# A change to a kernel

A Trainium2 kernel in Tile. Each change is traced through the code before it is run; then its result is given, and at the end why.

## The inputs

From the reference program:

~~~python
kernel_name = 'mk_seq_postln_d2_jaxref_r8_603be7'
~~~

The reference program's inputs, by name, type and shape:

~~~text
L0_attn_x: float32 [8, 512, 128]
L0_attn_Wq: float32 [128, 16, 64]
L0_attn_Wk: float32 [128, 16, 64]
L0_attn_Wv: float32 [128, 16, 64]
L0_attn_Wo: float32 [16, 64, 128]
L0_attn_proj: float32 [64, 64]
L0_attn_W1: float32 [128, 512]
L0_attn_b1: float32 [512]
L0_attn_W2: float32 [512, 128]
L0_attn_b2: float32 [128]
L0_attn_ln1_g: float32 [128]
L0_attn_ln1_b: float32 [128]
L0_attn_ln2_g: float32 [128]
L0_attn_ln2_b: float32 [128]
L0_ffn_w1: float32 [8, 128, 64]
L0_ffn_b1: float32 [8, 64]
L0_ffn_w2: float32 [8, 64, 128]
L0_ffn_b2: float32 [8, 128]
L0_ffn_centroids: float32 [8, 128]
L0_ffn_w_route: float32 [8, 128]
L1_attn_wq: float32 [128, 128]
L1_attn_bq: float32 [128]
L1_attn_wk: float32 [128, 128]
L1_attn_bk: float32 [128]
L1_attn_wv: float32 [128, 128]
L1_attn_bv: float32 [128]
L1_attn_wo: float32 [128, 128]
L1_attn_bo: float32 [128]
L1_ffn_gate_w: float32 [8, 128]
L1_ffn_gate_b: float32 [8]
L1_ffn_w1: float32 [8, 128, 176]
L1_ffn_b1: float32 [8, 176]
L1_ffn_w3: float32 [8, 128, 176]
L1_ffn_b3: float32 [8, 176]
L1_ffn_w2: float32 [8, 176, 128]
L1_ffn_b2: float32 [8, 128]
L1_ffn_sw1: float32 [128, 176]
L1_ffn_sb1: float32 [176]
L1_ffn_sw3: float32 [128, 176]
L1_ffn_sb3: float32 [176]
L1_ffn_sw2: float32 [176, 128]
L1_ffn_sb2: float32 [128]
~~~

## The kernel

This version passes the check below. Parts that the changes do not touch are left out, as marked.

~~~python
import bisect
import math
import sys
import types
from contextlib import ExitStack, contextmanager
import concourse.bass as bass
import concourse.tile as tile
from concourse import mybir
from concourse.masks import make_identity, make_upper_triangular
from concourse._compat import with_exitstack
F32 = mybir.dt.float32
HALF = mybir.dt.float32r
AF = mybir.ActivationFunctionType
ALU = mybir.AluOpType
AX = mybir.AxisListType
PSUM = bass.MemoryType.PSUM
P = 128
B, N, D = 8, 512, 128
NT = N // P
H, M = 16, 64
HM = H * M
FC = 4
E1 = 8
H2, HD2 = 16, 8
V1 = H2 // 2 * 3 * (HD2 + 1)
E2, HF2 = 8, 176
F2 = (E2 + 1) * HF2
FC2 = (F2 + P - 1) // P
HB2 = HF2 - P
TR = 2 * P
GROUPS = ((0, 1, 2, 3, 4), (5,))
SORTED = sum(len(g) for g in GROUPS)
ROWS = [TR if len(g) > 1 else P for g in GROUPS]
SLOTS = [(E2 * N * len(g) + (E2 - 1) * r + 1023) // 1024 * 1024 for g, r in zip(GROUPS, ROWS)]
W_1, W_3, W_R, W_2A, W_2B, W_B2, W_B = 0, 128, 256, 384, 512, 640, 768
NW = W_B + 4
EPS_KERN = 1e-6
SUM_LIMIT = 1e20
DN = 1.0 / math.sqrt(math.sqrt(64.0))
C_B1, C_MB1, C_BQ, C_BQR, C_BK, C_BKR, C_FB1, C_FB3 = 0, 4, 8, 9, 10, 11, 12, 12 + FC2
NCOL = 12 + 2 * FC2
R_G1, R_B1, R_G2, R_B2, R_FB2, R_BV, R_BO, R_GB = (128 * i for i in range(8))
NROW = 7 * 128 + E2
BANK, BANKS = 512, 8
KEPT_X = 4
LANES, TILE = 1 << 24, 4 * BANK
SCRATCH, KEYS_SCRATCH = 37162, 28702
SINGLES = (7, 6, 5, 4, 3, 2, 1, 0)
NEVER = 1e9
HALVES = [(p + 16) % 32 for p in range(32)]
WAITS = mybir.DependencyInfo(mybir.DependencyClass.Sync, mybir.DependencyReason.DATA)
LATER = 8
PERIOD = 40.0
URGENT = {
# ... lines 55 to 76 left out
def at_line(line):
    code = (lambda f, args, kwargs: f(*args, **kwargs)).__code__
    return types.FunctionType(code.replace(co_firstlineno=line), globals())
class Work:
    def __init__(self, engine):
        self.engine, self.calls, self.us, self.lands = engine, [], 0.0, 0.0
        self.before, self.after = set(), []
        self.tiles, self.part = set(), None
        self.outs, self.apart, self.port, self.bytes = 1, None, False, 0
class Schedule:
    HANDOVER = {"PE": 0.25, "DVE": 0.14, "ACT": 0.15, "POOL": 0.11, "SP": 0.12}
    KEPT = {"PE": 0.0, "DVE": 0.12, "ACT": 0.13, "POOL": 0.12, "SP": 0.0}
    REFILL = 0.1
    TWO_PORTS = ("tensor_tensor", "scalar_tensor_tensor", "tensor_scalar", "tensor_copy")
    RATE, DEEP = 400e3, 3.0
    EARLY = {"DVE": 0.3, "POOL": 0.15}
    NAMES = {"tensor": "PE", "vector": "DVE", "scalar": "ACT", "gpsimd": "POOL", "sync": "SP"}
    def __init__(self, tc):
        self.tc, self.works, self.seen = tc, [], {}
        self.psum, self.sizes, self.brief = None, [], []
        self.group, self.issued = None, False
        self.due = PERIOD * B
        self.ends = {}
        self.behind = None
        self.part, self.step = None, 0
        for name in self.NAMES:
            setattr(self, name, Recorder(self, name))
    def begin(self, stage, b):
        self.part, self.step = (stage, b), 0
    def banks(self, n, first, brief=True):
        if self.issued:
            return self.psum[:, first : first + n, :]
        self.sizes.append(n)
        if brief:
            self.brief.append(len(self.sizes) - 1)
        at = (len(self.sizes) - 1) * TILE
        return bass.AP(self.psum.tensor, at, [[LANES, P], [BANK, n], [1, BANK]])
    def settled(self, ap):
        if not isinstance(ap, bass.AP) or ap.space != PSUM:
            return ap
        p, at = divmod(ap.offset, LANES)
        n, at = divmod(at, TILE)
        row = BANKS * BANK
        return bass.AP(
            self.psum.tensor, p * row + self.bank[n] * BANK + at, [[row, ap.ap[0][1]], *ap.ap[1:]]
        )
    def do(self, name, what, outs, ins, us, lands=0.0, apart=None):
        if self.issued:
            return what(*outs, *ins)
        work = Work(self.NAMES[name])
        work.us, work.lands, work.outs, work.apart = us, lands, len(outs), apart
        if lands:
            work.bytes = 4 * min(math.prod(v[0].shape) for v in ((outs,) if len(ins) == 1 else (outs, ins)))
        work.calls.append((name, what, (*outs, *ins), {}, sys._getframe(1).f_lineno))
        self.add(work)
    @contextmanager
    def together(self, us=None):
        if self.issued:
            yield
            return
        self.group = Work(None)
        yield
        work, self.group = self.group, None
        if us is not None:
            work.us = us
        self.add(work)
    def record(self, name, method, args, kwargs):
        if self.issued:
            return getattr(getattr(self.tc.nc, name), method)(*args, **kwargs)
        work = self.group or Work(None)
        work.engine = self.NAMES[name]
        work.calls.append((name, method, args, kwargs, sys._getframe(2).f_lineno))
        if self.group is None:
            self.add(work)
        work.us += self.us(work.engine, method, args, kwargs, work)
        return None
    @staticmethod
    def us(engine, method, args, kwargs, work):
# ... lines 155 to 159 left out
        if engine == "PE":
            n = math.prod(args[0].shape[1:])
            if method == "transpose":
                return 0.11
            return 2 * max(0.1115, n / 1200 + 2.5e-3)
        if engine == "DVE":
            pointed = any(isinstance(a, bass.AP) and a.shape[-1] == 1 for a in args[2:])
            work.port = method in Schedule.TWO_PORTS and all(a.space != PSUM for a in aps)
            return 0.07 + n * 1.03e-3 + (0.06 if pointed or method == "reciprocal" else 0.0)
        if engine == "ACT":
            if any(a is AF.Gelu or a == AF.Gelu for a in args[2:]):
                return 4.5
            each = (kwargs.get(k) for k in ("bias", "scale"))
            return 0.07 + n * 0.83e-3 + 0.1 * sum(isinstance(a, bass.AP) for a in each)
        if method == "tensor_tensor" and args[3] == ALU.pow:
            return 1.0
        work.port = method == "tensor_tensor"
# ... lines 177 to 180 left out
    def tiling(call):
        args = call[2]
        k, m = args[1].shape[0], math.prod(args[1].shape[1:])
        return 32 if k <= 32 else 64 if k <= 64 else P, 32 if m <= 32 else 64 if m <= 64 else P
    @staticmethod
    def place(ap):
        dims = ap.ap
        if ap.space == bass.MemoryType.DRAM:
            last = ap.offset + sum(s * (n - 1) for s, n in dims)
            return ap.tensor.name, 0, 0, ap.offset, last
        row = dims[0][0]
        p, at = divmod(ap.offset, row)
        last = at + sum(s * (n - 1) for s, n in dims[1:])
        if ap.space == PSUM:
            at, last = at // BANK * BANK, last // BANK * BANK + BANK - 1
        return ap.tensor.name, p, p + dims[0][1] - 1, at, last
    def add(self, work):
        me = len(self.works)
        self.works.append(work)
        self.ends[me], work.part = self.due, self.part and (*self.part, self.step)
        if self.behind is not None:
            work.before.add(self.behind)
        for _, _, args, kwargs, _ in work.calls:
            operands = [a for a in (*args, *kwargs.values()) if isinstance(a, bass.AP)]
            for i, ap in enumerate(operands):
                apart = work.apart if ap.space == bass.MemoryType.DRAM else None
                self.depend(me, self.place(ap), i < work.outs, apart)
                if ap.space == PSUM:
                    work.tiles.add(ap.offset % LANES // TILE)
    def depend(self, me, place, writes, apart=None):
        tensor, p0, p1, e0, e1 = place
        kept = []
        for entry in self.seen.get(tensor, ()):
            who, wrote, (q0, q1, f0, f1), other = entry
            over = q0 <= p1 and p0 <= q1 and f0 <= e1 and e0 <= f1
            if apart is not None and apart == other:
                kept.append(entry)
                continue
            if over and (writes or wrote) and who != me:
                self.works[me].before.add(who)
            if not (writes and apart is None and over and p0 <= q0 and q1 <= p1 and e0 <= f0 and f1 <= e1 and who != me):
                kept.append(entry)
        kept.append((me, writes, (p0, p1, e0, e1), apart))
        self.seen[tensor] = kept
    def hold_back(self):
        users = {n: [] for n in self.brief}
        for i, w in enumerate(self.works):
            for n in w.tiles:
                if n in users:
                    users[n].append(i)
        for using in users.values():
            chain, needs = set(), set()
            for i in range(using[0], using[-1] + 1):
                before = self.works[i].before
                if i in using or before & chain:
                    if i in using:
                        needs |= before
                    chain.add(i)
            roots = [i for i in using if not self.works[i].before & chain]
            for i in roots:
                self.works[i].before |= needs - chain
    def order(self):
        self.tilings = [
            (self.tiling(w.calls[0]), self.tiling(w.calls[-1])) if w.engine == "PE" else None for w in self.works
        ]
        urgency = self.latest_alone()
        best = self.forward([
            u + URGENT.get(w.part, 0.0) + URGENT.get((w.part and w.part[0], w.engine), 0.0)
            for u, w in zip(urgency, self.works)
        ])
        self.makespan, self.starts, self.bank = best
        return [i for _, i in self.starts]
    def latest_alone(self):
        works, line, open_ = self.works, [], [len(w.before) for w in self.works]
        ready = [i for i, n in enumerate(open_) if not n]
        while ready:
            line.append(ready.pop())
            for j in works[line[-1]].after:
                open_[j] -= 1
                if not open_[j]:
                    ready.append(j)
        assert len(line) == len(works)
        latest = [0.0] * len(works)
        for i in reversed(line):
            w, end = works[i], self.ends[i]
            for j in w.after:
                end = min(end, latest[j] - self.HANDOVER[w.engine])
            latest[i] = end - max(w.us, w.bytes and 0.3 + w.bytes / self.RATE + w.lands)
        return latest
# ... lines 270 to 279 left out
        open_, at, ready = [len(w.before) for w in works], [0.0] * len(works), {e: [] for e in free}
# ... lines 281 to 372 left out
    def __init__(self, schedule, name):
        self.schedule, self.name = schedule, name
    def __getattr__(self, method):
        return lambda *args, **kwargs: self.schedule.record(self.name, method, args, kwargs)
class Ring:
    def __init__(self, places):
        self.places, self.turn = places, 0
    def next(self):
        self.turn += 1
        return self.places[(self.turn - 1) % len(self.places)]
@with_exitstack
def kernel_body(ctx: ExitStack, tc: tile.TileContext, i: dict, out: bass.AP):
    nc = Schedule(tc)
    mem = ctx.enter_context(tc.tile_pool(name="mem", bufs=1))
    psum = ctx.enter_context(tc.tile_pool(name="psum", bufs=1, space=PSUM))
    def keep(name, shape, dtype=F32):
        return mem.tile(shape, dtype, tag=name, name=name)
    def load(name, shape, src, eng=nc.sync):
        t = keep(name, shape)
        eng.dma_start(t, src)
        return t
    scratch = keep("scratch", [P, SCRATCH])
    top = {"k": 0, "r": 0, "r_early": KEYS_SCRATCH}
    def place(side, *shape):
        n = math.prod(shape)
        at = top[side]
        top[side] += n
        assert top[side] <= (KEYS_SCRATCH if side != "r_early" else SCRATCH), (side, top)
        v = scratch[:, at : at + n]
        if len(shape) == 2:
            v = v.rearrange("p (a b) -> p a b", b=shape[1])
        elif len(shape) == 3:
            v = v.rearrange("p (a b c) -> p a b c", b=shape[1], c=shape[2])
        return v
    nc.psum = psum.tile([P, BANKS, BANK], F32, tag="ps", name="ps")
    def flat(v):
        return v.rearrange("p a b -> p (a b)")
# ... lines 410 to 412 left out
    IN_TURN = [*range(KEPT_X, B), *range(KEPT_X)]
    def x_of(b):
        return x_sb[:, b % KEPT_X]
    def load_x(b):
        nc.sync.dma_start(x_of(b), x_v[b])
# ... lines 418 to 435 left out
    rows = load("rows", [P, NROW], i["rows"].partition_broadcast(P))
# ... lines 437 to 453 left out
    def by_feature(name, width, src):
        t = keep(name, [P, width])
        for g in range(4):
            rows_ = slice(32 * g, 32 * g + 32)
            nc.sync.dma_start(t[rows_], src[rows_].rearrange("(j d) n -> d j n", d=HD2))
        return t
# ... lines 460 to 485 left out
    for n, at in enumerate((R_G1, R_B1)):
# ... lines 487 to 497 left out
    def by_pair(v):
        return v[:, 0 : NT * V1].rearrange("p (t u a e) -> p t u a e", t=NT, a=3, e=HD2 + 1)
# ... lines 500 to 508 left out
    x_d = [tc.dram_tile([n, D], F32, name=f"x_d{g}") for g, n in enumerate(SLOTS)]
# ... lines 510 to 514 left out
    def tiny(lane, shape, name, bufs=2, dtype=F32):
        key = f"{lane}_{name}"
        if key not in smalls:
            smalls[key] = Ring([
                place("k", *shape[1:])[0 : shape[0]] if lane == "k" else keep(f"{key}{n}", shape, dtype)
                for n in range(bufs)
            ])
        return smalls[key].next()
    def transpose4(dst_ps, src):
        with nc.together():
            for t in range(NT):
                nc.tensor.transpose(dst_ps[:, t * P : (t + 1) * P], src[:, t, :], ident)
    def bc_heads(v):
        return v.unsqueeze(2).to_broadcast([P, H, M])
    def hm(v):
        return v.rearrange("p (h m) -> p h m", m=M)
    def keys():
# ... lines 532 to 542 left out
        def fold(dst, wT):
            xp_ps = nc.banks(2, 0)
            for a in range(2):
                with nc.together():
                    for c in range(4):
                        nc.tensor.matmul(
                            xp_ps[:, a, c * P : (c + 1) * P], wT[:, 4 * a + c, :], bd, start=True, stop=True
                        )
            nc.scalar.activation(dst, flat(xp_ps), AF.Copy, scale=DN)
        def tokens(n):
            b = IN_TURN[n]
            if n >= KEPT_X:
                load_x(b)
            xT = xTs.next()
            tp = nc.banks(1, 0)[:, 0, :]
            transpose4(tp, x_of(b))
            nc.scalar.copy(xT, tp)
            nc.sync.dma_start(xT_d[b], xT)
            nc.vector.tensor_reduce(exs[:, b : b + 1], xT, AX.X, ALU.add)
            return xT, eks.next(), tiny("k", [P, NT], "mxt")
# ... lines 563 to 658 left out
        nc.vector.tensor_reduce(nmx, cbs, AX.X, ALU.max, negate=True)
# ... lines 660 to 692 left out
    nc.part, nc.due = None, PERIOD * B
    rings = {}
    def ring(name, n, *shape, side="r"):
        rings[name] = Ring([place(side, *shape) for _ in range(n)])
# ... lines 697 to 703 left out
        ring(name, n, width, side="r_early")
# ... lines 705 to 718 left out
    def tile2(tag, name=None, bufs=None):
        return rings[tag].next()
    def psa(name, lane="b"):
        return nc.banks(2, 4) if lane == "f" else nc.banks(4, 0)
    def psb(name, lane="b", brief=True):
        return nc.banks(1, 6 if lane == "f" else 7, brief)[:, 0, :]
    def tok(v):
        return v.rearrange("p (t d) -> p t d", d=D)
    def row(at, n=D):
        return rows[:, at : at + n].unsqueeze(1).to_broadcast([P, NT, n])
    def moments(lane, src, eps):
        st = tiny(lane, [P, NT, 6], "ln_st", 1)
        mv = tiny(lane, [P, NT, 2], "ln_mv")
        for t in range(NT):
            nc.vector.bn_stats(st[:, t, :], src[:, t, :])
        for t in range(NT):
            nc.vector.bn_aggr(mv[:, t, :], st[:, t, :])
        ve = tiny(lane, [P, NT], "ln_ve")
        nc.vector.tensor_scalar(ve, mv[:, :, 1], eps, None, ALU.add)
        rs = tiny(lane, [P, NT], "ln_rs")
        nc.gpsimd.tensor_tensor(rs, ve, nhalf[:, 0:NT], ALU.pow)
        return mv[:, :, 0], rs
    def layernorm(lane, dst, src, eps):
        mean, rs = moments(lane, src, eps)
        nm = tiny(lane, [P, NT], "ln_nm")
        nc.vector.scalar_tensor_tensor(nm, mean, -1.0, rs, ALU.mult, ALU.mult)
        for t in range(NT):
            nc.scalar.activation(
                dst[:, t, :], src[:, t, :], AF.Identity, bias=nm[:, t : t + 1], scale=rs[:, t : t + 1]
            )
    def to_features(lane, src, name, tag):
        tp = psb(f"tp_{name}", lane)
        transpose4(tp, src)
        d = tile2(tag)
        nc.scalar.copy(d, tp)
        return d
    def over_experts(v, e):
        return v.unsqueeze(2).to_broadcast([P, NT, e])
    def spread(dst, rows_d, first, width):
        at = 0
        while at < dst.shape[0]:
            e = (first + at) // width
            n = min((e + 1) * width - first, dst.shape[0]) - at
            nc.sync.dma_start(dst[at : at + n, :], rows_d[e].partition_broadcast(n))
            at += n
# ... lines 764 to 943 left out
    def head_columns(h, t, second=0):
        at = t * V1 + h // 2 * 3 * (HD2 + 1) + (2 * (h % 2) - second) * (HD2 + 1)
        return slice(at, at + 32)
    def put(to, of):
        tc.nc.sync.dma_start(to, of.unsqueeze(1).to_broadcast([P, 2, N]))
    def get(to, of):
        tc.nc.sync.dma_start(to, of.rearrange("r c n -> r (c n)"))
# ... lines 951 to 986 left out
    def attention_output(dst, xb, at):
        atT = to_features("a", tok(at), "at", "a_t")
        op = psb("aop")
        with nc.together():
            for t in range(NT):
                nc.tensor.matmul(
                    op[:, t * D : (t + 1) * D], atT[:, t * P : (t + 1) * P], aw[:, 3, :], start=True, stop=True
                )
        res = tile2("a_res")
        nc.gpsimd.tensor_tensor(tok(res), xb, row(R_BO), ALU.add)
        nc.vector.tensor_tensor(res, op, res, ALU.add)
        layernorm("a", dst, tok(res), 1e-5)
# ... lines 999 to 1002 left out
        at = tile2("a_o1")
        at5 = at.rearrange("p (t k a d) -> p t k a d", k=2, a=2, d=HD2)
        def combinations(j):
            both = []
            for n, name in ((1, "kx"), (0, "qx")):
                to = quarters[name].next()
                nc.do(
                    "sync", get, (to.bitcast(F32),), (halves_d[b, n].rearrange("(r j) c n -> r j c n", j=4)[:, j],), 0.6, 2.0,
                )
                both.append(to)
            return both
# ... lines 1014 to 1037 left out
            tr = psb("tr")
# ... lines 1039 to 1067 left out
        at = tile2("a_o1")
        def scores(j, qz):
            sc = psa("sc")[:, 0:2, :]
            for a in range(2):
                half = slice(64 * a, 64 * a + 64)
                nc.tensor.matmul(sc[:, a, :], qz[half, j, :], kr[half, :], start=True, stop=True)
            nm = tiny("a", [P, 2], "nm")
            nc.vector.tensor_reduce(nm, sc, AX.X, ALU.max, negate=True)
            pr = tile2("f_eq").rearrange("p (a n) -> p a n", a=2)
            for a in range(2):
                nc.scalar.activation(pr[:, a, :], sc[:, a, :], AF.Exp, bias=nm[:, a : a + 1])
            return pr
# ... lines 1080 to 1101 left out
            tr = psb("tr")
# ... lines 1103 to 1222 left out
    def experts_weights():
        zeros = scratch[:, zeros_at : zeros_at + (E2 + 1) * P]
        nc.gpsimd.memset(zeros, 0.0)
        to = w_d.rearrange("e p c -> p e c")
        low, high = slice(64, 64 + HB2), slice(64 + HB2, P)
        def nothing(rows_, at, width):
            nc.sync.dma_start(
                to[rows_, :, at : at + width],
                zeros[rows_, 0 : (E2 + 1) * width].rearrange("p (e c) -> p e c", c=width),
            )
        for half in (0, 64):
            nothing(slice(0, P), W_R + half + HB2, 64 - HB2)
        for rows_ in (slice(0, 64), high):
            nothing(rows_, W_2B, D)
            nothing(rows_, W_B + 2, 2)
        for n, length in enumerate(SLOTS):
            for c in range(0, length, 8 * P):
                nc.sync.dma_start(
                    x_d[n][c : c + 8 * P].rearrange("(p r) d -> p (r d)", p=P), zeros[:, 0 : 8 * D]
                )
        f1, f3 = (i[n].rearrange("p (e j) -> p e j", j=HF2) for n in ("fw1", "fw3"))
# ... lines 1244 to 1252 left out
        nc.tensor.transpose(lin_ps, cols[:, C_FB1 : C_FB1 + 2 * FC2], ident)
        lin = rings["m_y"].places[0][0 : 2 * FC2, 0:P]
        nc.vector.tensor_copy(lin, lin_ps)
        nc.sync.dma_start(lin_d, lin)
        for n in range(2):
            b_ = lin_d[n * FC2 : (n + 1) * FC2].rearrange("c p -> (c p)")[0:F2].rearrange("(e j) -> j e", j=HF2)
            nc.sync.dma_start(to[:, :, W_B + n : W_B + n + 1], b_[0:P].unsqueeze(2))
            nc.sync.dma_start(to[low, :, W_B + 2 + n : W_B + 3 + n], b_[P:].unsqueeze(2))
        return load("sw", [P, NW], w_d[E2])
    nc.behind = nc.marked
# ... lines 1263 to 1267 left out
    for name, at, n in (
        ("m_gr", feed_forward_at + 3 * FC2 * P, 5), ("m_ta", KEYS_SCRATCH, 4), ("m_tb", KEYS_SCRATCH + 4 * N, 4),
    ):
        assert name != "m_gr" or at + n * N <= feed_forward_end
        rings[name] = Ring([scratch[:, at + N * k : at + N * (k + 1)] for k in range(n)])
    def side_by_side():
        for w, name in ((fw1, "fw1"), (fw3, "fw3")):
            nc.vector.memset(w[:, F2:], 0.0)
            nc.sync.dma_start(w[:, 0:F2], i[name])
        nc.sync.dma_start(fw2, i["fw2"].rearrange("c p d -> p c d"))
        nc.scalar.activation(flat(fw2), flat(fw2), AF.Copy, scale=0.5)
        nc.sync.dma_start(fw2[tail : tail + E2 + 1, FC2 - 1, :], i["fb2"])
    steps = keep("steps", [P, 5 * E2])
    steps_ps = nc.banks(1, 0)[:, 0, 0 : 5 * E2]
    nc.tensor.matmul(steps_ps, ones, above[:, 0 : 5 * E2], start=True, stop=True)
    nc.vector.tensor_copy(steps, steps_ps)
    begins, begin_tiles = {}, {}
    for n, r in sorted({(len(g), r) for g, r in zip(GROUPS, ROWS)}):
        begins[n], begin_tiles[n] = keep(f"begins{n}", [P, E2]), keep(f"begin_tiles{n}", [P, E2])
        nc.vector.tensor_scalar(begins[n], steps[:, 0:E2], float(n * N), None, ALU.mult)
        nc.vector.tensor_scalar(begin_tiles[n], steps[:, 0:E2], float(n * N // r), None, ALU.mult)
    slots = keep("slots", [P, B, 2, NT], mybir.dt.int32)
    gates = keep("gates", [P, B, 2, NT])
    for name in ("m_ua", "m_up"):
        for v in rings[name].places:
            nc.gpsimd.memset(v, 0.0)
    between = keep("between", [1, 1])
    done = {}
    def apart(kind, group, inst, behind=()):
        if (kind, group) not in done:
            for one in behind:
                for name in done.get(one, ()):
                    tc.add_manual_dep(inst.ins, name, WAITS, reason="rows come from any of them")
        done.setdefault((kind, group), []).append(inst.ins.name)
        if kind != "gather":
            key = f"{'slots' if kind == 'scatter' else 'tiles'}{group}"
            tc.declare_no_dep(
                inst.ins, group=key,
                reason="different tokens have different slots, and different tiles different rows",
            )
            tc.add_to_no_dep_group(key, inst.ins)
    def scatter(group):
        def go(rows_d, tokens_, slots_):
            tc.nc.gpsimd.memset(between, 0.0)
            inst = tc.nc.gpsimd.indirect_dma_start(
                out=rows_d, out_offset=bass.IndirectOffsetOnAxis(ap=slots_, axis=0), in_=tokens_, in_offset=None
            )
            apart("scatter", group, inst)
        return go
    def gather(group):
        def go(to, rows_d, slots_):
            inst = tc.nc.gpsimd.indirect_dma_start(
                out=to, out_offset=None, in_=rows_d, in_offset=bass.IndirectOffsetOnAxis(ap=slots_, axis=0)
            )
            apart("gather", group, inst, [("store", group)])
        return go
    def number(at, most):
        return tc.nc.values_load(
            at, engines=[mybir.EngineType.SP], min_val=0, max_val=most,
            skip_runtime_bounds_check_because="made of counts of tokens that add up to no more than the slots",
        )
    def fetch_weights(w, weights, expert):
        e = number(expert, E2 - 1)
        tc.nc.sync.dma_start(w, weights[bass.ds(e, 1)].rearrange("o p c -> (o p) c"))
    def fetch_tokens(group):
        def go(x, rows_d, first):
            r = ROWS[group]
            inst = tc.nc.sync.dma_start(x, rows_d[bass.ds(number(first, SLOTS[group] - r), r)].rearrange("(t p) d -> p t d", p=P))
            apart("fetch", group, inst, [("scatter", group)])
        return go
    def store_tokens(group):
        def go(rows_d, y, first):
            r = ROWS[group]
            apart("store", group, tc.nc.sync.dma_start(rows_d[bass.ds(number(first, SLOTS[group] - r), r)].rearrange("(t p) d -> p t d", p=P), y))
        return go
    def gated(h1, h3, r1, r3, w, u, up):
        low = slice(64, 64 + HB2)
        with nc.together():
            nc.scalar.activation(u[:, 0], h1, AF.Identity, bias=w[:, W_B : W_B + 1])
            nc.scalar.activation(u[low, 1], r1, AF.Identity, bias=w[low, W_B + 2 : W_B + 3])
        nc.vector.scalar_tensor_tensor(up[:, 0], h3, w[:, W_B + 1 : W_B + 2], u[:, 0], ALU.add, ALU.mult)
        nc.vector.scalar_tensor_tensor(
            up[low, 1], r3, w[low, W_B + 3 : W_B + 4], u[low, 1], ALU.add, ALU.mult
        )
        nc.scalar.activation(u, up, AF.Tanh, scale=0.5)
        nc.vector.scalar_tensor_tensor(up, u, 1.0, up, ALU.add, ALU.mult)
    def sort(b, xa, begin, group, rows_d):
        xT, sc, cnt = router(xa)
        taken = tiny("m", [P, NT * E2], "taken", 1)
        nc.vector.tensor_scalar(taken, cnt.rearrange("p t e -> p (t e)"), 1.5, None, ALU.is_lt)
        ps = psb("sp")[:, 0 : 2 * NT * E2]
        with nc.together():
            nc.tensor.matmul(ps[:, 0 : NT * E2], above, taken, start=True, stop=True)
            nc.tensor.matmul(ps[:, NT * E2 :], ones, taken, start=True, stop=True)
        ps = ps.rearrange("p (a t e) -> p a t e", a=2, e=E2)
        base = tiny("m", [P, NT + 1, E2], "base", 1)
        nc.vector.tensor_copy(base[:, 0], begin)
        for t in range(NT):
            nc.vector.tensor_tensor(base[:, t + 1], base[:, t], ps[:, 1, t], ALU.add)
        slot = tiny("m", [P, NT, E2], "slot", 1)
        nc.vector.tensor_tensor(slot, ps[:, 0], base[:, 0:NT], ALU.add)
        picked = tile2("m_t0")[:, 0 : 4 * NT * E2].rearrange("p (k t e) -> p k t e", t=NT, e=E2)
        for k in range(2):
            nc.vector.scalar_tensor_tensor(picked[:, k], cnt, float(k), slot, ALU.is_equal, ALU.mult)
            nc.vector.scalar_tensor_tensor(picked[:, 2 + k], cnt, float(k), sc, ALU.is_equal, ALU.mult)
        two = tiny("m", [P, 4, NT], "two")
        nc.vector.tensor_reduce(two, picked, AX.X, ALU.add)
        nc.vector.tensor_copy(slots[:, b], two[:, 0:2])
        nc.vector.tensor_scalar(gates[:, b], two[:, 2:4], 0.5, None, ALU.mult)
        for t in range(NT):
            for k in range(2):
                nc.do(
                    "gpsimd", scatter(group), (rows_d,), (xa[:, t, :], slots[:, b, k, t : t + 1]),
                    1.31, 3.1, ("slots", group),
                )
        nc.step = 1
        res = tile2("m_res")
        nc.gpsimd.tensor_tensor(
            tok(res), xa, sw[:, W_B2 : W_B2 + D].unsqueeze(1).to_broadcast([P, NT, D]), ALU.add
        )
        hp = nc.banks(2, 0)
        rp = psb("rp")
        with nc.together():
            for to, at in ((hp[:, 0, :], W_1), (rp, W_R), (hp[:, 1, :], W_3)):
                nc.tensor.matmul(to, sw[:, at : at + P], xT, start=True, stop=True)
        both = tile2("m_h")
        u, g = both[:, 0:2], both[:, 2:4]
        nc.gpsimd.memset(g[:, 1], 0.0)
        gated(hp[:, 0, :], hp[:, 1, :], rp[64 : 64 + HB2], rp[0:HB2], sw, u, g)
        yp = psb("yp")
        for t in range(NT):
            with nc.together():
                for a, at in enumerate((W_2A, W_2B)):
                    nc.tensor.matmul(
                        yp[:, t * D : (t + 1) * D], g[:, a, t * P : (t + 1) * P], sw[:, at : at + D],
                        start=(a == 0), stop=(a == 1),
                    )
        nc.vector.scalar_tensor_tensor(res, yp, 0.5, res, ALU.mult, ALU.add)
        nc.sync.dma_start(xs_d[b], res)
        return base[:, NT]
    def tiles(n, end, group, rows_d, weights_of):
        tr = ROWS[group]
        most, each, nt = 2 * N * n // tr + E2 - 1, n * N // tr, tr // P
        left = tiny("m", [P, E2], "left", 1)
        nc.vector.scalar_tensor_tensor(left, end, 1.0 / tr, begin_tiles[n], ALU.mult, ALU.subtract)
        room = tile2("m_t0")
        over = room[:, 0 : E2 * each].rearrange("p (e k) -> p e k", e=E2)
        nc.vector.tensor_tensor(
            over, left.unsqueeze(2).to_broadcast([P, E2, each]),
            steps[:, 0:each].unsqueeze(1).to_broadcast([P, E2, each]), ALU.is_gt,
        )
        count = tiny("m", [P, E2], "count")
        nc.vector.tensor_reduce(count, over, AX.X, ALU.add)
        earlier = tiny("m", [P, E2, E2], "earlier", 1)
        nc.vector.tensor_tensor(
            earlier, tri.rearrange("p (e f) -> p e f", f=E2),
            count.unsqueeze(1).to_broadcast([P, E2, E2]), ALU.mult,
        )
        upto = tiny("m", [P, E2], "upto")
        nc.vector.tensor_reduce(upto, earlier, AX.X, ALU.add)
        nc.vector.tensor_tensor(upto, upto, count, ALU.add)
        room = tile2("m_t0")
        past = room[:, 0 : most * E2].rearrange("p (i e) -> p i e", e=E2)
        nc.vector.tensor_tensor(
            past, upto.unsqueeze(1).to_broadcast([P, most, E2]),
            steps[:, 0:most].unsqueeze(2).to_broadcast([P, most, E2]), ALU.is_le,
        )
        expert = tiny("m", [P, 5 * E2], "expert", 1)[:, 0:most]
        nc.vector.tensor_reduce(expert, past, AX.X, ALU.add)
        nc.vector.tensor_tensor(past, past, count.unsqueeze(1).to_broadcast([P, most, E2]), ALU.mult)
        at = tiny("m", [P, 5 * E2], "at", 1)[:, 0:most]
        nc.vector.tensor_reduce(at, past, AX.X, ALU.add)
        nc.vector.scalar_tensor_tensor(at, at, -1.0, steps[:, 0:most], ALU.mult, ALU.add)
        nc.vector.scalar_tensor_tensor(at, expert, float(each), at, ALU.mult, ALU.add)
        listed = tiny("m", [P, 2, 5 * E2], "listed", 1, mybir.dt.int32)
        nc.vector.tensor_scalar(listed[:, 0, 0:most], expert, float(E2 - 1), None, ALU.min)
        nc.vector.tensor_scalar(listed[:, 1, 0:most], at, float(tr), None, ALU.mult)
        for j in range(most):
            nc.step = j // 4
            which, first = (listed[0:1, k, j : j + 1] for k in range(2))
            w, x = weights_of.next(), tile2("m_x")[:, 0:tr].rearrange("p (t d) -> p t d", d=D)
            nc.do("sync", fetch_weights, (w,), (w_d, which), 0.9, 2.0)
            nc.do("sync", fetch_tokens(group), (x,), (rows_d, first), 0.9, 2.0, ("tiles", group))
            xt = psb("xt")[:, 0:tr]
            with nc.together():
                for a in range(nt):
                    nc.tensor.transpose(xt[:, a * P : (a + 1) * P], x[:, a, :], ident)
            xf = tile2("m_xf")[:, 0:tr]
            nc.vector.tensor_copy(xf, xt)
            hp = nc.banks(2, 0)
            with nc.together():
                for to, c in ((hp[:, 0, 0:tr], W_1), (hp[:, 0, tr : 2 * tr], W_R), (hp[:, 1, 0:tr], W_3)):
                    nc.tensor.matmul(to, w[:, c : c + P], xf, start=True, stop=True)
            u, g = (tile2(n_).rearrange("p (a n) -> p a n", a=2)[:, :, 0:tr] for n_ in ("m_ua", "m_up"))
            rest = hp[:, 0, tr : 2 * tr]
            gated(hp[:, 0, 0:tr], hp[:, 1, 0:tr], rest[64 : 64 + HB2], rest[0:HB2], w, u, g)
            yp = psb("yp")[:, 0:tr].rearrange("p (t d) -> p t d", d=D)
            with nc.together():
                for b in range(nt):
                    for a, c in enumerate((W_2A, W_2B)):
                        nc.tensor.matmul(
                            yp[:, b, :], g[:, a, b * P : (b + 1) * P], w[:, c : c + D],
                            start=(a == 0), stop=(a == 1),
                        )
            y = tile2("m_y")[:, 0:tr].rearrange("p (t d) -> p t d", d=D)
            nc.vector.scalar_tensor_tensor(
                y, w[:, W_B2 : W_B2 + D].unsqueeze(1).to_broadcast([P, nt, D]), 2.0, yp, ALU.mult, ALU.add
            )
            nc.do("sync", store_tokens(group), (rows_d,), (y, first), 0.9, 2.0, ("tiles", group))
    def combine(b, group, rows_d, dst):
        xs = tile2("m_xs")
        nc.sync.dma_start(xs, xs_d[b])
        for k in range(2):
            y = tok(tile2("m_ya"))
            for t in range(NT):
                nc.do("gpsimd", gather(group), (y[:, t, :],), (rows_d, slots[:, b, k, t : t + 1]), 1.25, 3.1)
            for t in range(NT):
                nc.vector.scalar_tensor_tensor(
                    tok(xs)[:, t, :], y[:, t, :], gates[:, b, k, t : t + 1], tok(xs)[:, t, :], ALU.mult, ALU.add
                )
        layernorm("m", tok(xs), tok(xs), 1e-5)
        nc.sync.dma_start(dst, tok(xs))
    def begin(b):
        nc.due = PERIOD * (b + 1)
        nc.begin(0, b)
        if b >= KEPT_X:
            load_x(b)
        xT = tile2("f_xT")
        nc.sync.dma_start(xT, xT_d[b])
        linear_attention_and_ffn(b, xT)
        nc.begin(1, b)
        first_mixture(b)
    waiting = []
    def combine_waiting():
        for n in waiting:
            for c in GROUPS[n]:
                nc.begin(5, c)
                combine(c, n, x_d[n], out_v[c])
        waiting.clear()
    begin(0)
    for b in range(B):
        if b + 1 < B:
            begin(b + 1)
            if b + 1 == B - 1 and SORTED < B:
                nc.begin(6, 0)
                side_by_side()
        nc.due = PERIOD * (b + 1)
        xa = tok(tile2("a_xa"))
        nc.begin(2, b)
        softmax_attention(b, xa)
        nc.begin(3, b)
        if b >= SORTED:
            combine_waiting()
            nc.begin(3, b)
            dense_mixture(xa, out_v[b], nc.gpsimd if b == B - 1 else nc.vector)
            continue
        group = next(n for n, g in enumerate(GROUPS) if b in g)
        length = len(GROUPS[group])
        if b == GROUPS[group][0]:
            end = begins[length]
        end = sort(b, xa, end, group, x_d[group])
        if b == GROUPS[group][-1]:
            combine_waiting()
            nc.due = PERIOD * (b + LATER)
            nc.begin(4, group)
            tiles(length, end, group, x_d[group], rings["m_w"])
            waiting.append(group)
    combine_waiting()
    nok = tiny("a", [P, 1], "nok", 1)
    nc.vector.tensor_reduce(nok, bad, AX.X, ALU.max)
    nok_all = nc.banks(1, 0)[0:1, 0, 0:1]
    nc.tensor.matmul(nok_all, nok, ones[:, 0:1], start=True, stop=True)
    over = tiny("a", [1, 1], "over", 1, mybir.dt.int32)
    nc.vector.tensor_scalar(over, nok_all, float(P), None, ALU.add)
    nc.issue()
    flag = tc.nc.values_load(over[0:1, 0:1], min_val=0, max_val=P)
    with tc.If(flag > 0):
        if SORTED == B:
            side_by_side()
        with tc.For_i(0, B) as b:
            xg = tok(tile2("m_res"))
            nc.sync.dma_start(xg, x1_d[bass.ds(b, 1)].rearrange("o p t d -> (o p) t d"))
            xa = tok(tile2("a_xa"))
            general_attention(xg, xa)
            dense_mixture(xa, out_v[bass.ds(b, 1)].rearrange("o p t d -> (o p) t d"))
def _layout(inputs):
    import numpy as np
    g = {k: np.asarray(v) for k, v in inputs.items()}
    def columns(v):
        n = -(-v.size // P)
        padded = np.zeros(n * P, v.dtype)
        padded[: v.size] = v.reshape(-1)
        return padded.reshape(n, P).T
    def heads_out(w):
        return w.transpose(1, 2, 0).reshape(HM, D)
    half = HD2 // 2
    d = np.arange(D)
    other = (d // HD2) * HD2 + (d % HD2 + half) % HD2
    sign = np.where(d % HD2 < half, -1.0, 1.0).astype(np.float32)
    inv_freq = (np.float32(1.0) / np.float32(10000.0) ** (np.arange(0, HD2, 2, dtype=np.float32) / np.float32(HD2))).astype(np.float32)
# ... lines 1568 to 1570 left out
    def hidden(w, sw):
        return np.concatenate([w.transpose(1, 0, 2).reshape(D, E2 * HF2), sw], axis=1)
# ... lines 1573 to 1576 left out
    arrays = {
# ... lines 1578 to 1596 left out
        "tri": np.tile((np.arange(E2)[None, :] < np.arange(E2)[:, None]).astype(np.float32).reshape(1, -1), (P, 1)),
# ... lines 1598 to 1611 left out
def kernel(**inputs):
# ... lines 1613 to 1617 left out
    aps = {
        k[3:-5]: nc.dram_tensor(k, v.shape, mybir.dt.from_np(v.dtype), kind="ExternalInput").ap()
        for k, v in arrays.items()
    }
    out = nc.dram_tensor("out_0_dram", (B * N, D), F32, kind="ExternalOutput").ap()
# ... lines 1623 to 1627 left out
~~~

## The check

Each version is built for the chip and then run in the instruction-level simulator with its race detector on. The run must end, and the outputs must be finite and agree with the reference within bounds. A version can fail by a data race, a semaphore race, a deadlock, NaN or inf, wrong values, a read of memory that it has not written, or a refusal by the build. The simulator fills memory that was never written with NaN and refuses most reads of bytes that still belong to an earlier tile. Tile gives a tile its slot at its first write; tiles of one tag take their slots in the order in which the code first writes them, while other ready work may be reordered; a deadlock over slots is found when the kernel is built. The race detector takes semaphore waits and drains, with what follows from them, as order. Queue order serves between TensorE's matmuls and transposes, except in the row-tile case below; on another engine it does not order a compute instruction's write after an earlier compute instruction's read, whatever the distance. It also counts as data races, when nothing orders them, two engines on one PSUM bank and 32-partition quadrant, reads included; two matmuls from different row tiles of one tiling mode into one bank and quadrant; and two Pool instructions in which different Q7 cores both read or both write the same 16 partitions, the cores being counted from each operand's start partition. A wait on an engine's compute instruction covers its earlier compute instructions. Most reads of SBUF or PSUM bytes last written under another tensor's name are refused, padding included.

## Change 1, to the kernel above

~~~diff
--- before.py
+++ after.py
@@ -28,10 +28,10 @@
 FC2 = (F2 + P - 1) // P
 HB2 = HF2 - P
 TR = 2 * P
-GROUPS = ((0, 1, 2, 3, 4), (5,))
+GROUPS = ((0, 1, 2, 3, 4, 5),)
+FULL = {3: 9, 5: 8}
 SORTED = sum(len(g) for g in GROUPS)
-ROWS = [TR if len(g) > 1 else P for g in GROUPS]
-SLOTS = [(E2 * N * len(g) + (E2 - 1) * r + 1023) // 1024 * 1024 for g, r in zip(GROUPS, ROWS)]
+SLOTS = [(E2 * N * len(g) + (E2 - 1) * P + 1023) // 1024 * 1024 for g in GROUPS]
 W_1, W_3, W_R, W_2A, W_2B, W_B2, W_B = 0, 128, 256, 384, 512, 640, 768
 NW = W_B + 4
 EPS_KERN = 1e-6
@@ -213,7 +213,7 @@
         for entry in self.seen.get(tensor, ()):
             who, wrote, (q0, q1, f0, f1), other = entry
             over = q0 <= p1 and p0 <= q1 and f0 <= e1 and e0 <= f1
-            if apart is not None and apart == other:
+            if apart is not None and (apart == other or apart[0] == "slots" and other == ("tiles", apart[1])):
                 kept.append(entry)
                 continue
             if over and (writes or wrote) and who != me:
@@ -1281,11 +1281,11 @@
     steps_ps = nc.banks(1, 0)[:, 0, 0 : 5 * E2]
     nc.tensor.matmul(steps_ps, ones, above[:, 0 : 5 * E2], start=True, stop=True)
     nc.vector.tensor_copy(steps, steps_ps)
-    begins, begin_tiles = {}, {}
-    for n, r in sorted({(len(g), r) for g, r in zip(GROUPS, ROWS)}):
-        begins[n], begin_tiles[n] = keep(f"begins{n}", [P, E2]), keep(f"begin_tiles{n}", [P, E2])
+    begins = {}
+    for n in sorted({len(g) for g in GROUPS}):
+        begins[n] = keep(f"begins{n}", [P, E2])
         nc.vector.tensor_scalar(begins[n], steps[:, 0:E2], float(n * N), None, ALU.mult)
-        nc.vector.tensor_scalar(begin_tiles[n], steps[:, 0:E2], float(n * N // r), None, ALU.mult)
+    spent = keep("spent", [P, E2])
     slots = keep("slots", [P, B, 2, NT], mybir.dt.int32)
     gates = keep("gates", [P, B, 2, NT])
     for name in ("m_ua", "m_up"):
@@ -1299,27 +1299,32 @@
                 for name in done.get(one, ()):
                     tc.add_manual_dep(inst.ins, name, WAITS, reason="rows come from any of them")
         done.setdefault((kind, group), []).append(inst.ins.name)
-        if kind != "gather":
-            key = f"{'slots' if kind == 'scatter' else 'tiles'}{group}"
+        if kind == "gather":
+            return
+        g, b = group[0], group[1]
+        mine = f"slots{g}" if kind == "scatter" else f"tiles{g}"
+        later = [f"slots{g}-{c}" for c in GROUPS[g] if c > b]
+        for key in (f"tiles{g}", mine) if kind == "scatter" else (mine, *later):
             tc.declare_no_dep(
                 inst.ins, group=key,
-                reason="different tokens have different slots, and different tiles different rows",
+                reason="different tokens have different slots, different tiles different rows, and full tiles no more slots",
             )
+        for key in (mine, f"{mine}-{b}") if kind == "scatter" else (mine,):
             tc.add_to_no_dep_group(key, inst.ins)
-    def scatter(group):
+    def scatter(group, b):
         def go(rows_d, tokens_, slots_):
             tc.nc.gpsimd.memset(between, 0.0)
             inst = tc.nc.gpsimd.indirect_dma_start(
                 out=rows_d, out_offset=bass.IndirectOffsetOnAxis(ap=slots_, axis=0), in_=tokens_, in_offset=None
             )
-            apart("scatter", group, inst)
+            apart("scatter", (group, b), inst)
         return go
     def gather(group):
         def go(to, rows_d, slots_):
             inst = tc.nc.gpsimd.indirect_dma_start(
                 out=to, out_offset=None, in_=rows_d, in_offset=bass.IndirectOffsetOnAxis(ap=slots_, axis=0)
             )
-            apart("gather", group, inst, [("store", group)])
+            apart("gather", (group,), inst, [("store", (group, b)) for b in GROUPS[group]])
         return go
     def number(at, most):
         return tc.nc.values_load(
@@ -1329,16 +1334,14 @@
     def fetch_weights(w, weights, expert):
         e = number(expert, E2 - 1)
         tc.nc.sync.dma_start(w, weights[bass.ds(e, 1)].rearrange("o p c -> (o p) c"))
-    def fetch_tokens(group):
+    def fetch_tokens(group, upto, r):
         def go(x, rows_d, first):
-            r = ROWS[group]
             inst = tc.nc.sync.dma_start(x, rows_d[bass.ds(number(first, SLOTS[group] - r), r)].rearrange("(t p) d -> p t d", p=P))
-            apart("fetch", group, inst, [("scatter", group)])
+            apart("fetch", (group, upto, r), inst, [("scatter", (group, b)) for b in GROUPS[group] if b <= upto])
         return go
-    def store_tokens(group):
+    def store_tokens(group, upto, r):
         def go(rows_d, y, first):
-            r = ROWS[group]
-            apart("store", group, tc.nc.sync.dma_start(rows_d[bass.ds(number(first, SLOTS[group] - r), r)].rearrange("(t p) d -> p t d", p=P), y))
+            apart("store", (group, upto), tc.nc.sync.dma_start(rows_d[bass.ds(number(first, SLOTS[group] - r), r)].rearrange("(t p) d -> p t d", p=P), y))
         return go
     def gated(h1, h3, r1, r3, w, u, up):
         low = slice(64, 64 + HB2)
@@ -1377,7 +1380,7 @@
         for t in range(NT):
             for k in range(2):
                 nc.do(
-                    "gpsimd", scatter(group), (rows_d,), (xa[:, t, :], slots[:, b, k, t : t + 1]),
+                    "gpsimd", scatter(group, b), (rows_d,), (xa[:, t, :], slots[:, b, k, t : t + 1]),
                     1.31, 3.1, ("slots", group),
                 )
         nc.step = 1
@@ -1405,16 +1408,18 @@
         nc.vector.scalar_tensor_tensor(res, yp, 0.5, res, ALU.mult, ALU.add)
         nc.sync.dma_start(xs_d[b], res)
         return base[:, NT]
-    def tiles(n, end, group, rows_d, weights_of):
-        tr = ROWS[group]
-        most, each, nt = 2 * N * n // tr + E2 - 1, n * N // tr, tr // P
+    def tiles(n, end, group, rows_d, weights_of, upto, tr, most):
+        each, nt, whole = n * N // tr, tr // P, tr == TR
         left = tiny("m", [P, E2], "left", 1)
-        nc.vector.scalar_tensor_tensor(left, end, 1.0 / tr, begin_tiles[n], ALU.mult, ALU.subtract)
+        nc.vector.tensor_tensor(left, end, begins[n], ALU.subtract)
+        nc.vector.scalar_tensor_tensor(left, left, 1.0 / tr, spent, ALU.mult, ALU.subtract)
         room = tile2("m_t0")
         over = room[:, 0 : E2 * each].rearrange("p (e k) -> p e k", e=E2)
+        first_step = 1 if whole else 0
         nc.vector.tensor_tensor(
             over, left.unsqueeze(2).to_broadcast([P, E2, each]),
-            steps[:, 0:each].unsqueeze(1).to_broadcast([P, E2, each]), ALU.is_gt,
+            steps[:, first_step : first_step + each].unsqueeze(1).to_broadcast([P, E2, each]),
+            ALU.is_ge if whole else ALU.is_gt,
         )
         count = tiny("m", [P, E2], "count")
         nc.vector.tensor_reduce(count, over, AX.X, ALU.add)
@@ -1423,31 +1428,42 @@
             earlier, tri.rearrange("p (e f) -> p e f", f=E2),
             count.unsqueeze(1).to_broadcast([P, E2, E2]), ALU.mult,
         )
-        upto = tiny("m", [P, E2], "upto")
-        nc.vector.tensor_reduce(upto, earlier, AX.X, ALU.add)
-        nc.vector.tensor_tensor(upto, upto, count, ALU.add)
+        before = tiny("m", [P, E2], "before", 1)
+        nc.vector.tensor_reduce(before, earlier, AX.X, ALU.add)
+        until = tiny("m", [P, E2], "until", 1)
+        nc.vector.tensor_tensor(until, before, count, ALU.add)
+        begun = tiny("m", [P, E2 + 1], "begun", 1)
+        nc.vector.scalar_tensor_tensor(begun[:, 0:E2], steps[:, 0:E2], float(each), spent, ALU.mult, ALU.add)
+        nc.vector.tensor_scalar(begun[:, E2:], steps[:, E2 : E2 + 1], float(each), None, ALU.mult)
+        further = tiny("m", [P, E2], "further", 1)
+        nc.vector.tensor_tensor(further, begun[:, 1:], begun[:, 0:E2], ALU.subtract)
+        nc.vector.tensor_tensor(further, further, count, ALU.subtract)
         room = tile2("m_t0")
         past = room[:, 0 : most * E2].rearrange("p (i e) -> p i e", e=E2)
         nc.vector.tensor_tensor(
-            past, upto.unsqueeze(1).to_broadcast([P, most, E2]),
+            past, until.unsqueeze(1).to_broadcast([P, most, E2]),
             steps[:, 0:most].unsqueeze(2).to_broadcast([P, most, E2]), ALU.is_le,
         )
         expert = tiny("m", [P, 5 * E2], "expert", 1)[:, 0:most]
         nc.vector.tensor_reduce(expert, past, AX.X, ALU.add)
-        nc.vector.tensor_tensor(past, past, count.unsqueeze(1).to_broadcast([P, most, E2]), ALU.mult)
+        nc.vector.tensor_tensor(past, past, further.unsqueeze(1).to_broadcast([P, most, E2]), ALU.mult)
         at = tiny("m", [P, 5 * E2], "at", 1)[:, 0:most]
         nc.vector.tensor_reduce(at, past, AX.X, ALU.add)
-        nc.vector.scalar_tensor_tensor(at, at, -1.0, steps[:, 0:most], ALU.mult, ALU.add)
-        nc.vector.scalar_tensor_tensor(at, expert, float(each), at, ALU.mult, ALU.add)
+        nc.vector.tensor_tensor(at, at, steps[:, 0:most], ALU.add)
+        nc.vector.tensor_scalar(at, at, begun[:, 0:1], None, ALU.add)
         listed = tiny("m", [P, 2, 5 * E2], "listed", 1, mybir.dt.int32)
         nc.vector.tensor_scalar(listed[:, 0, 0:most], expert, float(E2 - 1), None, ALU.min)
         nc.vector.tensor_scalar(listed[:, 1, 0:most], at, float(tr), None, ALU.mult)
+        if whole:
+            nc.vector.tensor_scalar(before, before, -1.0, float(most), ALU.mult, ALU.add)
+            nc.vector.scalar_tensor_tensor(count, before, 0.0, count, ALU.max, ALU.min)
+            nc.vector.tensor_tensor(spent, spent, count, ALU.add)
         for j in range(most):
             nc.step = j // 4
             which, first = (listed[0:1, k, j : j + 1] for k in range(2))
             w, x = weights_of.next(), tile2("m_x")[:, 0:tr].rearrange("p (t d) -> p t d", d=D)
             nc.do("sync", fetch_weights, (w,), (w_d, which), 0.9, 2.0)
-            nc.do("sync", fetch_tokens(group), (x,), (rows_d, first), 0.9, 2.0, ("tiles", group))
+            nc.do("sync", fetch_tokens(group, upto, tr), (x,), (rows_d, first), 0.9, 2.0, ("tiles", group))
             xt = psb("xt")[:, 0:tr]
             with nc.together():
                 for a in range(nt):
@@ -1473,7 +1489,7 @@
             nc.vector.scalar_tensor_tensor(
                 y, w[:, W_B2 : W_B2 + D].unsqueeze(1).to_broadcast([P, nt, D]), 2.0, yp, ALU.mult, ALU.add
             )
-            nc.do("sync", store_tokens(group), (rows_d,), (y, first), 0.9, 2.0, ("tiles", group))
+            nc.do("sync", store_tokens(group, upto, tr), (rows_d,), (y, first), 0.9, 2.0, ("tiles", group))
     def combine(b, group, rows_d, dst):
         xs = tile2("m_xs")
         nc.sync.dma_start(xs, xs_d[b])
@@ -1525,12 +1541,20 @@
         length = len(GROUPS[group])
         if b == GROUPS[group][0]:
             end = begins[length]
+            nc.vector.memset(spent, 0.0)
+            listed_rows = 2 * N * length
         end = sort(b, xa, end, group, x_d[group])
+        nc.due = PERIOD * (b + LATER)
+        if b in FULL:
+            nc.begin(4, group + 10 * b)
+            tiles(length, end, group, x_d[group], rings["m_w"], b, TR, FULL[b])
+            listed_rows -= TR * FULL[b]
         if b == GROUPS[group][-1]:
             combine_waiting()
             nc.due = PERIOD * (b + LATER)
             nc.begin(4, group)
-            tiles(length, end, group, x_d[group], rings["m_w"])
+            nc.vector.tensor_scalar(spent, spent, 2.0, None, ALU.mult)
+            tiles(length, end, group, x_d[group], rings["m_w"], b, P, listed_rows // P + E2 - 1)
             waiting.append(group)
     combine_waiting()
     nok = tiny("a", [P, 1], "nok", 1)
~~~

### Trace

1. The diff, hunk by hunk.
 - Constants: one group of six batches, `FULL = {3: 9, 5: 8}`, `ROWS` removed, `SLOTS` padded by `P`.
 - `depend`: a scatter skips earlier entries of its group's tiles.
 - Setup: `begins6` and `spent` replace the `begins`/`begin_tiles` pairs.
 - `apart`: keys per batch, extra no-dep groups `slots0-c`.
 - `scatter`, `gather`, `fetch_tokens` and `store_tokens` take a batch or tile height.
 - `tiles`: `tr` and `most` become arguments; new tinies `before`, `until`, `begun`, `further`; `spent` is updated.
 - Main loop: `tiles` runs at b=3, and twice at b=5.

2. Sizes. `SLOTS` = 8·512·6 + 7·128 = 25472, rounded up to 25600, which is 25 chunks of 1024, so the zeroing loop fits exactly. `steps` holds 0..39. A whole pass has `each` = 3072//256 = 12 and reads `steps[:, 1:13]`. The last pass has `each` = 24. `listed_rows` = 6144 − 2304 − 2048 = 1792, so `most` = 14 + 7 = 21. `over` takes 96 or 192 floats and `past` at most 168. The old five-batch group took 27·8 = 216 floats of `m_t0`, so the ring is wide enough. `expert`, `at` and `listed` have 40 places.

3. Are there always 9 full tiles at b=3? Four batches give 4096 picks over 8 experts. The remainders sum to at most 8·255 = 2040, and (4096 − 2040)/256 is above 8, so at least 9. At b=5, 6144 − 2304 = 3840 rows remain; (3840 − 2040)/256 is above 7, so at least 8. Hence no whole list reaches the tail past expert 7. For the last pass the rounded-up tiles number at most (1792 + 8·127)/128 = 21.9, so 21 is enough.

4. Count and clip. `left` is (end − begin)/tr − spent, exact in fp32. With `is_ge` against 1..12, `count` is the floor of `left`; with `is_gt` against 0..23 it is the ceiling. After the list is made, `spent` grows by min(count, max(most − before, 0)), which is exactly how many items of that expert are within the first `most`. `scalar_tensor_tensor(count, before, 0.0, count, ALU.max, ALU.min)` computes this. `count` is read by the list lines beforehand in program order. The doubling of `spent` before the last pass changes 256-row units to 128-row units.

5. Row starts. `begun[e]` is e·each + spent[e]; `further[e]` is begun[e+1] − begun[e] − count[e]. For item i of expert x, the sum over e < x telescopes to begun[x] − begun[0] − before[x], so `at` = begun[x] + i − before[x]. First item, x=0: spent[0]. A middle item, second tile of expert 3 at b=3 with spent 0: 36 + 1 = 37, row 9472, inside [9216, 12288). In the last pass, spare items start at 8·24 = 192; with at least 14 real tiles, the farthest is 198·128 = 25344, below 25600 − 128. Those rows were zeroed, so no read goes outside or to unwritten rows.

6. Is `begun` complete before `begun[:, 1:]` is read? Columns 0..7 come from one instruction and column 8 from the next; both write the same tile earlier in program order. `spent` is set by `memset` at b=0. `begun[:, 0:1]` as a pointer scalar is fp32, which the Trainium skill allows per partition. All operands are SBUF on VectorE starting at partition 0, so no PSUM or quadrant rule is touched.

7. Can a scatter of batch 4 overlap a tile of b=3? Whole tiles lie below floor(filled) of each expert, and later slots start at `end`, above them. So fetch and store of b=3 touch different rows from scatters of 4 and 5. The removed order is not needed for data.

8. Does a fetch see all its scatters? In `depend`, a fetch has `apart[0] == "tiles"`, so the new exemption does not apply and it follows every scatter recorded before it. Thus all scatters of b ≤ upto are issued when the first fetch of key (0,3,256), (0,5,256) or (0,5,128) is issued, and that fetch adds a synchronised dependency on each. Later fetches of the key add none; could one lose its automatic order once a batch-4 scatter is newest? Its no-dep list names only `slots0-4` and `slots0-5`, so an edge to older scatters is not waived, and it sits on the SP sequencer behind the first fetch's waits. This closes if the issued SP order is retained; `issue` is left out, so a small doubt stays.

9. Does a gather see all stores? Its key (0,) looks up ("store", (0, b)) for b=0..5. Batch 3 and batch 5 have lists, the latter for both heights; others return `()`. Gathers carry `apart` None, so the schedule places them after every store. The first gather waits on each one, and DMA completion semaphores are the order the Trainium skill requires for a DMA reading what another wrote. Later gathers follow on the same Pool sequencer.

10. Buffers shared by the passes. `listed` has one slot; the second call at b=5 rewrites it after eight fetches and stores. Those pass `which` and `first` as operands, so the reads are recorded and the writer follows them. `end` is `base[:, NT]`; the b=3 pass reads it before sort(4) rewrites `base`, again recorded. `m_ua`/`m_up` with tr=256 then 128 keep their zero half: the second plane still starts at n=256 and `gated` writes only `low` there, while tanh(0) and (0+1)·0 remain zero.

11. Stage keys. `begin(4, 30)` and `(4, 50)` miss in `URGENT.get`, which gives 0.0. `combine_waiting` at b=5 is empty; at b=6 it combines all six batches before the dense path, so every `out_v` row is written. `side_by_side` at b=6 is recorded after the b=5 passes.

12. Space. Two `keep`s of 32 bytes fewer and two `upto` slots fewer, against `before`, `until`, `further` and a nine-float `begun`: near zero. The total cannot be formed. `xs_d`, `m_x` and weights are unchanged. Uses of `ROWS` in left-out lines cannot be seen.

13. Weighing. Arithmetic, bounds and list lengths close. The riskiest access is a b=3 fetch or store running beside a batch-4 scatter in `x_d[0]`. Rows are kept apart by the floor count with `FULL` inside its guaranteed minimum, and the fetch's scatters are covered by the `b <= upto` dependencies. The forecast is a pass; the remaining risk is a race through no-dep bookkeeping.

Verdict before the run: it passes the check (chance of passing: 77 in 100).

### Result

The version passed the check.

## Why change 1 passed

A near version failed with a data race:

~~~text
RaceCondition: Single-core race (core 0)
READ(x_d0_111) without proper synchronization with prior op WRITE(x_d0_111) that updates DMASW0_49 to 48, but this READ only waited on DMASW0_49 >= 32. Both are SDMA packets (numbered per (queue, engine) ring, over the whole run, in the order their producers registered them): prior is packet #16 on SWDGE queue 0 (qPoolDynamic) engine 0; current is packets on HWDGE queue of SP (qSPDynamicHW) engines 0,1,2,3,4,5,6,7,8,9,10,11,12,13,14,15 (#259 on engine 0): different DMA queues, and nothing but a waited semaphore orders packets across queues. Remedy: wait the earlier DMA's semaphore before issui [cut]
[cut]
~~~

From that version to this one (the hunks that bear on the fault; 3 others are left out):

~~~diff
--- before.py
+++ after.py
@@ -1300,10 +1300,15 @@
                     tc.add_manual_dep(inst.ins, name, WAITS, reason="rows come from any of them")
         done.setdefault((kind, group), []).append(inst.ins.name)
-        if kind != "gather":
-            key = f"rows{group[0]}"
+        if kind == "gather":
+            return
+        g, b = group[0], group[1]
+        mine = f"slots{g}" if kind == "scatter" else f"tiles{g}"
+        later = [f"slots{g}-{c}" for c in GROUPS[g] if c > b]
+        for key in (f"tiles{g}", mine) if kind == "scatter" else (mine, *later):
             tc.declare_no_dep(
                 inst.ins, group=key,
                 reason="different tokens have different slots, different tiles different rows, and full tiles no more slots",
             )
+        for key in (mine, f"{mine}-{b}") if kind == "scatter" else (mine,):
             tc.add_to_no_dep_group(key, inst.ins)
     def scatter(group, b):
~~~

The weakest place is a fetch in `x_d[0]` that must see every scatter of its batches while batch 4's scatters may run beside batch 3's tiles. In the near version every scatter, fetch and store declared and joined one key, `rows{group[0]}`, so automatic edges between them were waived. Only the first fetch of a (group, upto, r) key got `tc.add_manual_dep`; later ones had no printed wait of their own.

Its message names an SP read of `x_d0_111` that waited `DMASW0_49 >= 32` while the prior Pool write raises it to 48. That is a fetch against a scatter; the message names no batch.

In the passing version a fetch declares `(mine, *later)`: `tiles0`, plus `slots0-4` and `slots0-5` at batch 3. Scatters join `slots0` and `slots0-{b}`, so those of batches up to `upto` are in no key that a fetch declares, and a fetch's edges to them, the manual ones of the first fetch included, are not waived. Scatters of later batches stay exempt, and whole tiles leave their slots alone.

The deciding rule, from the message and the Trainium skill's DMA page, is that only a waited completion semaphore orders DMAs across queues. That edges from fetches to these scatters come back follows from the code and the two runs.

On a chip. No chip run of this version is shown, and a pass in the simulator leaves that open.

The trace in hindsight. The forecast was right. Step 8 decided it: "an edge to older scatters is not waived" is the protection. Its quote "names only `slots0-4` and `slots0-5`" is false: the batch-3 fetch also declares `tiles0`, and a batch-5 fetch declares `tiles0` alone; no scatter joins `tiles0`, so the conclusion stands. Step 8 then leaned on retained SP order, a guess with `issue` left out, and step 13 credited the `b <= upto` dependencies, which by themselves give a wait only to the first fetch of a key. Step 9's Pool order for later gathers is likewise a guess; gathers return before any declaration. Step 1 is wrong to list `gather` among the functions that take a batch or tile height: it is still `gather(group)`, and only what it passes to `apart` changes. Step 11's claim that the stage keys miss in `URGENT` cannot be checked, because the table is left out, and `order` also looks up the stage with the engine, whatever the batch number. The run settles the no-dep doubt in the simulator. The sizes, list lengths and row bounds (25600, 21, 25344) recount correctly.

To carry over. When DMAs of one DRAM tensor are exempted from automatic ordering, check for each reader, not just the first of its key, which writers share a key that it declares; those left out must be the ones whose rows it needs.
